# A change to a kernel

A Trainium2 kernel in raw Bass. Each change is traced through the code before it is run; then its result is given, and at the end why.

## The inputs

From the reference program:

~~~python
kernel_name = 'mk_gnn_resnorm_d1_gnn_r8_3df9fb'
_drawn_inputs = setup_inputs
def setup_inputs(seed: int=0):
    np.random.seed(seed)
    _w = jnp.asarray
    def _rec_inputs():
        import jax
        import jax.numpy as jnp
        _gk = jax.random.key(seed)
        x = -0.0006008 + 1.001 * jax.random.normal(jax.random.fold_in(_gk, 1), (6250, 128), jnp.float32)
        src = jax.random.randint(jax.random.fold_in(_gk, 2), (100000,), 0, 6250, jnp.int32)
        dst = jax.random.randint(jax.random.fold_in(_gk, 3), (100000,), 0, 6250, jnp.int32)
        _o = jnp.argsort(dst, stable=True)
        src = src[_o]
        dst = dst[_o]
        edge_attr_128 = 0.000167468 + 1.0002 * jax.random.normal(jax.random.fold_in(_gk, 11), (100000, 128), jnp.float32)
        return (x, src, dst, edge_attr_128)
    x, src, dst, edge_attr_128 = _rec_inputs()
    def _L0_gnn_setup():
        import jax, jax.numpy as jnp
        import numpy as np
        N_NODES = 2500
        N_EDGES = 40000
        D = 128
        LN_EPS = 1e-05
        key = jax.random.key(seed)
        k1, k2, k3, k4 = jax.random.split(key, 4)
        x = jax.random.normal(k1, (N_NODES, D), dtype=jnp.float32)
        edge_index = jax.random.randint(k2, (2, N_EDGES), 0, N_NODES, dtype=jnp.int64)
        edge_attr = jax.random.normal(k3, (N_EDGES, D), dtype=jnp.float32)
        W = jax.random.normal(k4, (3 * D, D), dtype=jnp.float32) / np.sqrt(3 * D)
        b = jnp.zeros((D,), dtype=jnp.float32)
        gamma = jnp.ones((D,), dtype=jnp.float32)
        beta = jnp.zeros((D,), dtype=jnp.float32)
        return {'x': x, 'edge_index': edge_index, 'edge_attr': edge_attr, 'W': W, 'b': b, 'gamma': gamma, 'beta': beta}
    _L0_gnn_all = _L0_gnn_setup()
    _L0_gnn_in = {k: v for k, v in _L0_gnn_all.items() if k in ('W', 'b', 'gamma', 'beta')}
    del _L0_gnn_all
    return {'x': x, 'src': src, 'dst': dst, 'edge_attr_128': edge_attr_128, 'L0_gnn_W': _L0_gnn_in['W'], 'L0_gnn_b': _L0_gnn_in['b'], 'L0_gnn_gamma': _L0_gnn_in['gamma'], 'L0_gnn_beta': _L0_gnn_in['beta']}
def setup_inputs(seed=0):
    import zlib
    import numpy as np
    out = dict(_drawn_inputs(seed))
    spreads = {'L0_gnn_b': (0.0, 0.1), 'L0_gnn_gamma': (1.0, 0.2), 'L0_gnn_beta': (0.0, 0.1)}
    factors = {}
    for name, (base, spread) in spreads.items():
        noise = np.random.default_rng([zlib.crc32(name.encode()), seed]).standard_normal(out[name].shape)
        drawn = base * np.exp(spread * noise) if base else spread * noise
        out[name] = jnp.asarray(drawn.astype(out[name].dtype))
    for name, factor in factors.items():
        out[name] = (out[name] * factor).astype(out[name].dtype)
    return out
~~~

## The kernel

This version passes the check below. Parts that the changes do not touch are left out, as marked.

~~~python
import concourse.bass as bass
from concourse import mybir
from contextlib import ExitStack
F32 = mybir.dt.float32
BF16 = mybir.dt.bfloat16
I32 = mybir.dt.int32
ALU = mybir.AluOpType
ACT = mybir.ActivationFunctionType
AX = mybir.AxisListType
P = 128
D = 128
LN_EPS = 1e-5
COLS = 8
GE = P * COLS
HALF = GE // 2
# ... lines 16 to 18 left out
UJ = UNIT // P
# ... lines 20 to 27 left out
WR = 3 * WN
DU = 7
DV = 8
DC = 16
def bass_gnn_resnorm(nc, x, src, dst, edge, W, b, gamma, beta, out):
# ... lines 33 to 36 left out
    NG = -(-E // GE)
    OVER = NG * GE - E
    C = NG * COLS
# ... lines 40 to 73 left out
    with ctx:
        def sb(name, shape, dt=F32):
            return ctx.enter_context(nc.sbuf_tensor(name, shape, dt))
        def sem(name):
            return ctx.enter_context(nc.semaphore(name))
        def sems(name, n):
            return [sem(f"{name}{i}") for i in range(n)]
        bank = [ctx.enter_context(nc.psum_tensor(f"bank{i}", [P, 512], F32)) for i in range(8)]
# ... lines 82 to 88 left out
        before = sb("before", [P, P], BF16)
# ... lines 90 to 96 left out
        more = sb("more", [P, NB])
        w_mean = sb("w_mean", [P, 3])
        wc = sb("wc", [P, 3, D])
# ... lines 100 to 143 left out
        sums = room[:, 0:SUMS].rearrange("p (t c) -> p t c", t=NB)
# ... lines 145 to 171 left out
        only = small[:, at2:at2 + 4 * NB].rearrange("p (c b) -> p c b", c=4)
# ... lines 173 to 189 left out
        DM = DU * DC
# ... lines 191 to 203 left out
        eT = [turn[:, h * HALF:(h + 1) * HALF] for h in range(2)]
# ... lines 205 to 212 left out
        same = prod[:].rearrange("p j b -> p (j b)").bitcast(BF16)
# ... lines 214 to 237 left out
        CH = 7
# ... lines 239 to 248 left out
        yshift = y_small[:, NB * 10:NB * 11]
        B_BANK = (6, 7, 0, 1)
        E_BANK, H_BANK, T_BANK, A_BANK, O_BANK = 1, 2, 4, 5, 7
        ranks_early = bank[0][:, 0:BK]
        ranks_ps = bank[T_BANK][:, 384:384 + BK]
        turned = bank[T_BANK][:].bitcast(BF16)[:, 0:SJ * P]
        iota_ps = bank[T_BANK][:, 256:256 + P]
        o_ps = [bank[k][:, 0:2 * ROW].rearrange("p (v c) -> p v c", v=2) for k in (O_BANK, 0)]
        s_iota = sem("iotas_made")
        s_zero = sem("pool_constants_made")
        s_const = sem("dve_constants_made")
        s_idx_in = sem("src_loaded")
        s_dst_in = sem("dst_loaded")
        s_w = sem("weights_loaded")
        s_v = sem("gamma_loaded")
        s_vb = sem("other_vectors_loaded")
        s_x = sems("x_part_loaded", 6)
        s_xl = sem("x_last_loaded")
        s_dve = sem("dve_chain")
        s_wc = sem("weights_centred")
        s_bias = sem("bias_centred")
        s_idx_f = sem("indices_as_float")
        s_idx_t = sem("indices_turned")
        s_col = sem("index_columns_read")
        s_digit = sem("block_digits_made")
        s_dcnt = sem("digits_counted")
        s_spread = sem("digit_counts_spread")
        s_tot = sem("blocks_totalled")
        s_fold = sem("fold_tables_made")
        s_cc = sem("columns_counted")
        s_ccr = sem("column_counts_copied")
        s_pc = sem("columns_of_a_group_added")
        s_pt = sem("group_counts_spread")
        s_cnt = sem("edges_counted")
        s_dup = sem("repeats_counted")
        s_cnt_r = sem("counts_read")
        s_cum = sem("counts_summed")
        s_base = sem("starts_made")
        s_win = sem("windows_found")
        s_wbc = sem("windows_turned")
        s_wi = sem("windows_known")
        s_near = sem("window_offsets_made")
        s_near_st = sem("window_offsets_stored")
        s_xt = sem("x_turned")
        s_xc = sem("xT_copied")
        s_bm = sem("b_multiplied")
        s_bhi = sem("b_high_made")
        s_br = sem("b_high_taken_off")
        s_bmid = sem("b_mid_made")
        s_brr = sem("b_mid_taken_off")
        s_blo = sem("b_low_made")
        s_tab = sems("b_stored", 4)
        s_pads = sem("pads_known")
        s_fill = sem("odd_pads_filled")
        s_l0 = sem("units_by_group_known")
        s_lt = sem("units_by_group_turned")
        s_lr = sem("unit_of_each_place_known")
        s_lb = sem("unit_of_each_place_spread")
        s_fill0 = sem("even_pads_filled")
        s_l1 = sem("list_rows_made")
        s_l2 = sem("list_rows_picked")
        s_l3 = sem("list_entries_made")
        s_l4 = sem("list_entries_turned")
        s_list = sem("list_made")
        s_am = sem("a_multiplied")
        s_ahi = sem("a_high_made")
        s_ar = sem("a_high_taken_off")
        s_amid = sem("a_mid_made")
        s_arr = sem("a_mid_taken_off")
        s_alo = sem("a_low_made")
        s_ready = sem("summing_rooms_cleared")
        s_iota_ps = sem("iota_in_psum")
        s_rbase = sem("rank_bases_made")
        s_turn = sem("pool_turns")
        e_ready = sems("e_loaded", RING)
        e_turned = sem("e_turned")
        eT_ready = sem("eT_copied")
        w_ready = sems("window_loaded", RING)
        n_ready = sems("window_offsets_loaded", RING)
        b_sum = sem("b_parts_added")
# ... lines 329 to 334 stand in the diff
        pos_ready = sem("positions_made")
        lo_ready = sem("node_numbers_staged")
        st_ready = sem("rows_staged")
        st_free = sems("rows_scattered", RING)
        dst_t = sem("dst_turned")
        dsti_ready = sem("dst_indices_made")
        b_ready = sems("b_rows_gathered", RING)
        hs_ready = sems("hs_loaded", HS_RING)
        n_sel = sem("selectors_made")
        n_selT = sem("selectors_turned")
        n_selTc = sem("selT_copied")
        n_a = sem("a_rows_selected")
        n_pre = sem("pre_made")
        n_ssq = sem("squares_summed")
        n_std = sem("std_made")
        n_rs = sem("rstd_made")
        n_msg = sem("messages_made")
        n_o = sem("messages_summed")
        n_run = sem("runs_made")
        f_gain = sem("sums_times_gain")
        f_px = sem("x_and_lift_added")
        f_eb = sem("edges_times_lift")
        f_add = sem("terms_added")
        f_st = sem("final_stats")
        f_mv = sem("final_mean_and_variance")
        f_sd = sem("final_std")
        f_sc = sem("final_scales")
        f_ya = sem("act_final_rows")
        f_yd = sem("dve_final_rows")
        f_out = sem("output_stored")
        FIRST_REPEATS = 14
        COUNT_BANK = (7, 4)
        NCC = -(-(C // DC) // 4)
        FOLD_AT, A_AT, LIST_AT = (NCC + 1) // 2, 7, 8
        RANKS_AT = LIST_AT // 2 + 6
        assert 2 * RANKS_AT <= LEAD and A_AT + NQ <= LEAD - 2 and LIST_AT + 10 <= LEAD - FETCH and FOLD_AT < LIST_AT
        U0 = 5
        U1 = (NG - 1) // RING - 1
        def below(n, d, lim):
            return isinstance(n, int) and n + d < lim
        def group_trips(eng, step):
            for g in range(RING * U0):
                step(g, g % RING, g // RING)
            with eng.Fori(U0, U1) as u:
                for k in range(RING):
                    step(u * RING + k, k, u)
            for g in range(RING * U1, NG):
                step(g, g % RING, g // RING)
        def every_group(step):
            for g in range(NG):
                step(g, g % RING, g // RING)
        def pair_of(g, h):
            s = 2 * g + h - LEAD
            return s, s % HS_RING, s // HS_RING * 2, s // HS_RING
        def pair_trips(eng, step):
            whole = FUSED // HS_RING
            for s in range(-4, HS_RING):
                step(s, s % HS_RING, s // HS_RING * 2, s // HS_RING, lambda lag, s=s: s + lag >= 0)
            with eng.Fori(1, whole) as i:
                for c in range(HS_RING):
                    step(i * HS_RING + c, c, i * 2, i, lambda lag: True)
            for s in range(whole * HS_RING, FUSED):
                step(s, s % HS_RING, s // HS_RING * 2, s // HS_RING, lambda lag: True)
        def drain_trips(eng, n_trips, step):
            first = LOOPED // PAIRS
            for s in range(FUSED, LOOPED):
                step(s, s % HS_RING, s // HS_RING * 2, None, lambda lag: True)
            with eng.Fori(first, n_trips + (first - 1)) as i:
                for c in range(PAIRS):
                    step(i * PAIRS + c, c, i, None, lambda lag: True)
            for t in range(-PAIRS, 3):
                step((n_trips + first) * PAIRS + t, t % PAIRS, n_trips + first + t // PAIRS, None, lambda lag, t=t: t + lag < 0)
        HS_TURN = FUSED + FETCH
        hs_first = [next(m for m in range(HS_TURN, HS_TURN + PAIRS) if m % PAIRS == k) for k in range(PAIRS)]
        hs_base = [len(range(k, HS_TURN, HS_RING)) - hs_first[k] // PAIRS for k in range(PAIRS)]
        def hs_at(s, c, q, r, lag):
            if isinstance(s, int):
                m = s + lag
                if m < HS_TURN:
                    return m % HS_RING, m // HS_RING + 1
# ... lines 415 to 446 left out
        def _(sp):
# ... lines 448 to 560 left out
            for c in range(NCH):
                lo, hi = c * CH, (c + 1) * CH
# ... lines 563 to 567 left out
                if c < NCH - 1:
                    sp.dma_start(out_v[:, lo:hi, :], y2[:, lo:hi, :]).then_inc(f_out, 16)
                else:
                    sp.dma_start(out_v[:, lo:hi - 1, :], y2[:, lo:hi - 1, :]).then_inc(f_out, 16)
# ... lines 572 to 635 left out
        def _(pe):
            pe.wait_ge(s_const, 1)
            pe.wait_ge(s_iota, 12)
            def turn_indices(v, banks):
                for j in range(COLS):
                    o = bank[banks[j // 4]][:, 0:4 * NG].rearrange("p (j g) -> p j g", j=4)
                    mm = pe.transpose(o[:, j % 4, :], idx_f[:, v, j // 4 * HALF + j % 4:(j // 4 + 1) * HALF:4], ident[0:NG, 0:NG])
                return mm
            def x_turn(q):
# ... lines 645 to 651 left out
                for t in range(n):
                    mm = pe.transpose(bank[4 + q % 2][:, t * P:(t + 1) * P], x_in[:, 4 * q + t, :], ident[:])
                mm.then_inc(s_xt, 1)
            def b_mult(q):
# ... lines 656 to 659 left out
                for t in range(n):
                    mm = pe.matmul(bank[B_BANK[q % 4]][:, t * D:(t + 1) * D], xT[:, (4 * q + t) * P:(4 * q + t + 1) * P], wc[:, 1, :],
                                   start=(t == 0), stop=False, skip_group_check=True)
                mm.then_inc(s_bm, 1)
            def b_minus_high(q):
                n = min(4, NB - 4 * q)
                pe.wait_ge(s_bhi, q + 1)
                pe.matmul(bank[B_BANK[q % 4]][:, 0:n * D], minus_bf[:], b_st[:, q % 4, 0:n, 0, :], start=False, stop=False,
                          skip_group_check=True).then_inc(s_br, 1)
            def b_minus_mid(q):
                n = min(4, NB - 4 * q)
                pe.wait_ge(s_bmid, q + 1)
                pe.matmul(bank[B_BANK[q % 4]][:, 0:n * D], minus_bf[:], b_st[:, q % 4, 0:n, 1, :], start=False, stop=True,
                          skip_group_check=True).then_inc(s_brr, 1)
            def count_digits():
                pe.wait_ge(s_digit, 1)
                pe.wait_ge(s_col, 1)
                for t in range(C // DC):
                    mm = pe.matmul(bank[2][0:DM, 0:DV * DC], from_u[:, t, :, :].rearrange("p u c -> p (u c)"), has_v[:, :, t * DC:(t + 1) * DC],
                                   start=(t == 0), stop=(t == C // DC - 1))
                mm.then_inc(s_dcnt, 1)
            def count_columns(i):
# ... lines 682 to 684 left out
                for t in range(4 * i, min(4 * i + 4, C // DC)):
                    mm = pe.matmul(o[:, t % 4 * DV * DC:(t % 4 + 1) * DV * DC], from_u[:, t, :, :].rearrange("p u c -> p (u c)"),
                                   has_v[:, :, t * DC:(t + 1) * DC], start=True, stop=True)
                mm.then_inc(s_cc, 1)
            def add_columns():
                pe.wait_ge(s_ccr, NCC)
                pe.wait_ge(s_fold, 1)
                for c in range(DC):
                    mm = pe.matmul(bank[O_BANK][0:2 * DU, 0:C // DC * DV], fold[:, c, :, :].rearrange("p o u -> p (o u)"),
                                   by_col[:, :, :, c], start=(c == 0), stop=(c == DC - 1))
                mm.then_inc(s_pc, 1)
            def count_groups():
                pe.wait_ge(s_pt, 1)
                for v in range(DV):
                    mm = pe.matmul(bank[T_BANK][0:NG, v:DU * DV:DV], by_pair[:, v, :, :].rearrange("p t o -> p (t o)"), u_of,
                                   start=True, stop=True)
                mm.then_inc(s_cnt, 1)
# ... lines 702 to 730 left out
            pe.matmul(ranks_early, ones_f[0:1, :], start[0:1, :], start=True, stop=False, skip_group_check=True)
            def ranks(g, k):
                pe.wait_ge(hot_made, g + 1)
                if not below(g, 0, 1):
                    pe.wait_ge(rank_read, g)
                    for j in range(COLS):
                        pe.matmul(ranks_early, not_before[:], hot[slot(k, -1)][:, j, :], start=False, stop=False, skip_group_check=True)
                for j in range(COLS):
                    mm = pe.matmul(ranks_early, before[:], hot[k][:, j, :], start=False, stop=(j == COLS - 1), skip_group_check=True)
                mm.then_inc(rank_mm, 1)
            def ranks_from_base(g, k):
# ... lines 742 to 746 left out
                pe.matmul(ranks_ps, ident[0:NG, g:g + 1].to_broadcast([NG, P]), cum[0:NG, :], start=True, stop=False, skip_group_check=True)
                for j in range(COLS):
                    mm = pe.matmul(ranks_ps, before[:], hot[k][:, j, :], start=False, stop=(j == COLS - 1), skip_group_check=True)
                mm.then_inc(rank_mm, 1)
            def turn_edges(g, k, u, h):
# ... lines 752 to 754 left out
                    pe.wait_ge(eT_ready, 2 * g + h)
                for t in range(4):
                    j = 4 * h + t
                    mm = pe.transpose(bank[E_BANK][:, t * P:(t + 1) * P], e_sb[:, k, j * D:(j + 1) * D], ident[:])
                mm.then_inc(e_turned, 1)
            def a_mult(q):
                n = min(4, NB - 4 * q)
                if q == 0:
                    pe.wait_ge(s_bias, 1)
                    pe.wait_ge(s_dup, 1)
                if q >= 2:
                    pe.wait_ge(s_alo, q - 1)
                for t in range(n):
                    pe.matmul(bank[A_BANK + q % 2][:, t * D:(t + 1) * D], xT[:, (4 * q + t) * P:(4 * q + t + 1) * P], wc[:, 0, :],
                              start=(t == 0), stop=False, skip_group_check=True)
                pe.matmul(bank[A_BANK + q % 2][:, 0:n * D].rearrange("p (t d) -> p t d", t=n), ones_f[0:1, :],
                          bc[0:1, :].unsqueeze(1).to_broadcast([1, n, D]), start=False, stop=False, skip_group_check=True).then_inc(s_am, 1)
            def a_minus_high(q):
                n = min(4, NB - 4 * q)
                pe.wait_ge(s_ahi, q + 1)
                pe.matmul(bank[A_BANK + q % 2][:, 0:n * D], minus_bf[:], tabA[:, 4 * q:4 * q + n, 0, :], start=False, stop=False,
                          skip_group_check=True).then_inc(s_ar, 1)
            def a_minus_mid(q):
                n = min(4, NB - 4 * q)
                pe.wait_ge(s_amid, q + 1)
                pe.matmul(bank[A_BANK + q % 2][:, 0:n * D], minus_bf[:], tabA[:, 4 * q:4 * q + n, 1, :], start=False, stop=True,
                          skip_group_check=True).then_inc(s_arr, 1)
            def turn_units():
                pe.wait_ge(s_l0, 1)
                pe.matmul(bank[T_BANK][0:1, 0:NR], t_now, ident[0:NR, 0:NR], start=True, stop=True).then_inc(s_lt, 1)
            def spread_places():
                pe.wait_ge(s_lr, 1)
                pe.matmul(bank[T_BANK][:, 0:NLIST], ones_f[0:1, :], r_row, start=True, stop=True)
                for c in range(4):
                    mm = pe.matmul(bank[O_BANK][:, c:c + 1], r_row[:, c * P:(c + 1) * P], ones_f[0:1, 0:1], start=True, stop=True)
                mm.then_inc(s_lb, 1)
            def pick_rows():
                pe.wait_ge(s_l1, 1)
                for c in range(4):
                    mm = pe.matmul(bank[T_BANK][:, c * 2 * NB:(c + 1) * 2 * NB], chosen[:, c * P:(c + 1) * P], put, start=True, stop=True)
                mm.then_inc(s_l2, 1)
            def turn_entries():
                pe.wait_ge(s_l3, 1)
                for v in range(2):
                    for c in range(4):
                        mm = pe.matmul(bank[(T_BANK, O_BANK)[v]][0:1, c * P:(c + 1) * P], ent[:, v, c:c + 1], ident[:], start=True, stop=True)
                mm.then_inc(s_l4, 1)
            regs = [pe.alloc_register(f"pe_blk{v}") for v in range(2)]
            def sum_tile(s, c, jj, fused=False):
                kk, o = sel_at(s, c, -2, fused), o_ps[o_at(s, c, -2)]
                if jj == 0:
                    pe.wait_ge(n_msg, s - 1)
                    if not below(s, -3, 1):
                        pe.wait_ge(n_run, 2 * (s - 3))
                mm = pe.matmul(o[:, jj // UJ, :], sel[kk][:, jj, :], msg_room[:, o_at(s, c, -2), jj, :],
                               start=(jj % UJ == 0), stop=(jj % UJ == UJ - 1))
                if jj == SJ - 1:
                    mm.then_inc(n_o, 1)
            def sum_pair(s, c):
                for jj in range(SJ):
                    sum_tile(s, c, jj)
            def turn_selectors(s, c, fused=False):
                pe.wait_ge(n_sel, s + 2)
                if not below(s, 1, 1):
                    pe.wait_ge(n_selTc, s + 1)
                for j in range(SJ):
                    mm = pe.transpose(turned[:, j * P:(j + 1) * P], sel_top[sel_at(s, c, 1, fused)][:, j, :], ident_bf[:])
                mm.then_inc(n_selT, 1)
            def select_tile(s, c, at, jj):
                b2 = (c + 1) % 2
                if jj == 0:
                    pe.wait_ge(n_selTc, s + 2)
                    if not below(s, 1, 2):
                        pe.wait_ge(n_pre, s)
                for part in range(3):
                    mm = pe.matmul(bank[A_BANK + b2][:, jj * D:(jj + 1) * D], selT[b2][:, jj * P:(jj + 1) * P],
                                   tabA[:, bass.ds(at[jj // UJ], 1), part, :], start=(part == 0), stop=(part == 2))
                if jj == SJ - 1:
                    mm.then_inc(n_a, 1)
            def select_a(s, c, at):
# ... lines 835 to 853 stand in the diff
                    for t in range(4):
                        pick_t = hot_dT[k % 2][0:WR, (4 * h + t) * P:(4 * h + t + 1) * P]
                        mm = pe.matmul(bank[H_BANK + h][:, t * D:(t + 1) * D], pick_t, win[0:WR, k, h, :], start=False, stop=(t == 3),
                                       skip_group_check=True)
                    mm.then_inc(h_done, 1)
                ranks(0, 0)
                def step(g, k, u):
                    for h in range(2):
                        s, c, q, r = pair_of(g, h)
                        if not below(s, 1, 0):
                            if below(s, 0, 0):
                                pe.wait_ge(s_list, 1)
                                pe.wait_ge(s_alo, NQ)
                            at = entry(pe, regs, blk_i, s + 1, NB - 1)
                        summing, selecting = not below(s, -2, 0), not below(s, 1, 0)
                        if g > 0:
                            turn_edges(g, k, u, h)
                        elif h == 0:
                            first_edges(0)
                            first_edges(1)
                        t = 2 * g + h
                        if A_AT < t <= A_AT + NQ:
                            a_minus_high(t - A_AT - 1)
                        if summing:
                            for jj in range(SJ):
                                sum_tile(s, c, jj, True)
                        if selecting:
                            pe.wait_ge(n_sel, s + 2)
                        if h == 0 and g + 1 < RANKS_AT:
                            ranks(g + 1, slot(k, 1))
                        elif h == 0 and g + 1 < NG:
                            ranks_from_base(g + 1, slot(k, 1))
                        if selecting:
                            turn_selectors(s, c, True)
                        edges_times_w(g, k, h)
                        if selecting:
                            select_a(s, c, at)
                        for i in range(2 * t, min(2 * t + 2, NCC)):
                            count_columns(i)
                        if t == FOLD_AT:
                            add_columns()
                        if t == FOLD_AT + 1:
                            count_groups()
                        if t == LIST_AT + 1:
                            sum_counts()
                        if t == LIST_AT + 3:
                            turn_units()
                        if t == LIST_AT + 5:
                            spread_places()
                        if t == LIST_AT + 7:
                            pick_rows()
                        if t == LIST_AT + 9:
                            turn_entries()
                        if A_AT < t <= A_AT + NQ:
                            a_minus_mid(t - A_AT - 1)
                        if A_AT <= t < A_AT + NQ:
                            a_mult(t - A_AT)
                every_group(step)
            with pe.Else():
                pe.wait_ge(s_idx_f, 2)
                pe.wait_ge(s_col, 1)
                turn_indices(1, (2, 3)).then_inc(dst_t, 1)
                for i in range(NCC):
                    count_columns(i)
                add_columns()
                count_groups()
                sum_counts()
                turn_units()
                spread_places()
                pick_rows()
                turn_entries()
                for q in range(NQ):
                    a_mult(q)
                    a_minus_high(q)
                    a_minus_mid(q)
                ranks(0, 0)
                def step(g, k, u):
                    for h in range(2):
                        turn_edges(g, k, u, h)
                        if h == 0 and not (isinstance(g, int) and g == NG - 1):
# ... lines 934 to 939 left out
                        for t in range(4):
                            mm = pe.matmul(bank[H_BANK + h][:, t * D:(t + 1) * D], eT[h][:, t * P:(t + 1) * P], wc[:, 2, :],
                                           start=True, stop=True)
                        mm.then_inc(h_done, 1)
# ... lines 944 to 964 left out
            for c in range(NCH):
                lo, mid, hi = c * CH, c * CH + 4, (c + 1) * CH
# ... lines 967 to 969 left out
                pe.matmul(first[:], ident[:], x_in[:, lo:mid, :], start=True, stop=False)
                pe.matmul(second[:, 0:(hi - mid) * D], ident[:], x_in[:, mid:hi, :], start=True, stop=False)
                pe.wait_ge(f_eb, c + 1)
                pe.matmul(first[:], ident[:], y2[:, lo:mid, :], start=False, stop=True)
                pe.matmul(second[:, 0:(hi - mid) * D], ident[:], y2[:, mid:hi, :], start=False, stop=True).then_inc(f_px, 1)
        @block.scalar
        def _(act):
# ... lines 977 to 1010 left out
            def copy_edges(g, h):
# ... lines 1012 to 1014 left out
                nc.scalar.copy(eT[h], bank[E_BANK][:]).then_inc(eT_ready, 1)
            def stage_rows(g, k, h):
                act.wait_ge(h_done, 2 * g + h + 1)
                nc.scalar.copy(stage[:, k, 4 * h:4 * h + 4, 0:D],
                               bank[H_BANK + h][:].rearrange("p (t d) -> p t d", t=4)).then_inc(st_ready, 1)
# ... lines 1020 to 1104 left out
            for c in range(NCH + STD_LAG):
# ... lines 1106 to 1110 left out
                if d >= 0:
                    act.wait_ge(f_mv, d + 1)
                    lo, hi = d * CH, (d + 1) * CH
                    nc.scalar.activation(ystd[:, lo:hi], ymv[:, lo:hi, 1], ACT.Sqrt, bias=eps[:]).then_inc(f_sd, 1)
# ... lines 1115 to 1121 left out
        def _(dve):
# ... lines 1123 to 1144 left out
            def repeats(lo, hi):
                for d in range(1, COLS):
                    m = COLS - d
                    eq = same[:, 0:(hi - lo) * m].rearrange("p (g j) -> p g j", j=m)
                    link(nc.vector.tensor_tensor(eq, hv[:, lo:hi, d:COLS], hv[:, lo:hi, 0:m], ALU.is_equal))
                    link(nc.vector.tensor_tensor(dv[:, lo:hi, d:COLS], dv[:, lo:hi, d:COLS], eq, ALU.add))
# ... lines 1151 to 1157 left out
            for o in range(2):
                half = slice(o * COLS, (o + 1) * COLS)
# ... lines 1160 to 1167 left out
            link(nc.vector.tensor_tensor(wc[:], w_sb, w_mean[:].unsqueeze(2).to_broadcast([P, 3, D]), ALU.subtract))
# ... lines 1169 to 1171 left out
            nc.vector.tensor_tensor(wc[:], wc[:], sgn[:].unsqueeze(1).to_broadcast([P, 3, D]), ALU.mult).then_inc(s_wc, 1)
# ... lines 1173 to 1205 left out
            halves = idx_f[:, 1, :].rearrange("g (h e) -> g h e", h=2)
            nc.vector.tensor_reduce(w_high[:], halves, AX.X, ALU.max)
            link(nc.vector.tensor_reduce(w_low[:], halves, AX.X, ALU.min))
# ... lines 1209 to 1275 left out
            QUARTER = (NG - FIRST_REPEATS) // 2
            blocks_ps = bank[A_BANK][:, 0:QUARTER * COLS].rearrange("p (g j) -> p g j", j=COLS)
            def blocks_to_psum(part):
                lo = FIRST_REPEATS + part * QUARTER
                dve.wait_ge(s_blo, NQ)
                link(nc.vector.tensor_copy(blocks_ps, hv[:, lo:lo + QUARTER, :]))
            def later_repeats(part, d):
                lo = FIRST_REPEATS + part * QUARTER
                m, now = COLS - d, slice(lo, lo + QUARTER)
# ... lines 1285 to 1351 left out
            def clear_sums(i):
                lo, hi = i * NB // 4, (i + 1) * NB // 4
                nc.vector.memset(sums[:, lo:hi, :], 0.0).then_inc(s_ready, 1)
# ... lines 1355 to 1487 left out
            with dve.Else():
# ... lines 1489 to 1521 left out
                def step(g, k, u):
# ... lines 1523 to 1536 left out
                    for h in range(2):
# ... lines 1538 to 1545 left out
                        nc.vector.tensor_tensor(stage[:, k, 4 * h:4 * h + 4, 0:D],
                                                bank[H_BANK + h][:].rearrange("p (t d) -> p t d", t=4),
# ... lines 1548 to 1584 left out
            for c in range(NCH + 1):
                if c < NCH:
                    dve.wait_ge(f_px, c + 1)
                    dve.wait_ge(f_gain, c + 1)
                    for v, (lo, hi) in enumerate(((c * CH, c * CH + 4), (c * CH + 4, (c + 1) * CH))):
                        yc = y[:, lo:hi, :]
                        terms = bank[Y_BANKS[c % 2][v]][:, 0:(hi - lo) * D].rearrange("p (t d) -> p t d", t=hi - lo)
# ... lines 1592 to 1600 left out
                if c > 0:
                    lo, hi = (c - 1) * CH, c * CH
                    dve.wait_ge(f_sd, c)
                    link(nc.vector.reciprocal(yrstd[:, lo:hi], ystd[:, lo:hi]))
                    nc.vector.scalar_tensor_tensor(yshift[:, lo:hi], ymv[:, lo:hi, 0], -1.0, yrstd[:, lo:hi],
                                                   ALU.mult, ALU.mult).then_inc(f_sc, 1)
                    if c - 1 not in ACT_CHUNKS:
                        for t in range(lo, hi):
# ... lines 1609 to 1631 left out
~~~

## The check

Each version is built for the chip and then run in the instruction-level simulator with its race detector on. The run must end, and the outputs must be finite and agree with the reference within bounds. A version can fail by a data race, a semaphore race, a deadlock, NaN or inf, wrong values, a read of memory that it has not written, or a refusal by the build. The simulator fills memory that was never written with NaN and refuses most reads of bytes that still belong to an earlier tile. The race detector takes semaphore waits and drains, with what follows from them, as order. Queue order serves between TensorE's matmuls and transposes, except in the row-tile case below; on another engine it does not order a compute instruction's write after an earlier compute instruction's read, whatever the distance. It also counts as data races, when nothing orders them, two engines on one PSUM bank and 32-partition quadrant, reads included; two matmuls from different row tiles of one tiling mode into one bank and quadrant; and two Pool instructions in which different Q7 cores both read or both write the same 16 partitions, the cores being counted from each operand's start partition. A wait on an engine's compute instruction covers its earlier compute instructions. Most reads of SBUF or PSUM bytes last written under another tensor's name are refused, padding included.

## Change 1, to the kernel above

~~~diff
--- before.py
+++ after.py
@@ -329,6 +329,7 @@
         hdt_made = sem("dst_selectors_made")
         hot_made = sem("block_onehot_made")
         h_done = sem("edges_multiplied")
+        w_half = sem("half_of_features_multiplied")
         rank_mm = sem("ranks_summed")
         rank_read = sem("ranks_read")
         rank_sum = sem("ranks_reduced")
@@ -835,19 +836,25 @@
                 for jj in range(SJ):
                     select_tile(s, c, at, jj)
             with pe.If_eq(groups_without_window(pe), 0):
+                halves = [0]
+                def half_products(h):
+                    for lo in range(0, P, P // 2):
+                        rows_of = slice(lo, lo + P // 2)
+                        for t in range(4):
+                            mm = pe.matmul(bank[H_BANK + h][:, t * D:(t + 1) * D], eT[h][rows_of, t * P:(t + 1) * P], wc[rows_of, 2, :],
+                                           start=(lo == 0 and t == 0), stop=False, skip_group_check=True)
+                        mm.then_inc(w_half, 1)
+                        halves[0] += 1
+                        pe.wait_ge(w_half, halves[0])
                 def first_edges(h):
                     turn_edges(0, 0, 0, h)
                     pe.wait_ge(eT_ready, h + 1)
-                    for t in range(4):
-                        pe.matmul(bank[H_BANK + h][:, t * D:(t + 1) * D], eT[h][:, t * P:(t + 1) * P], wc[:, 2, :],
-                                  start=(t == 0), stop=False, skip_group_check=True)
+                    half_products(h)
                 def edges_times_w(g, k, h):
                     if not below(g, 0, 1):
                         pe.wait_ge(eT_ready, 2 * g + h + 1)
                         pe.wait_ge(st_ready, 2 * g + h - 1)
-                        for t in range(4):
-                            pe.matmul(bank[H_BANK + h][:, t * D:(t + 1) * D], eT[h][:, t * P:(t + 1) * P], wc[:, 2, :], start=(t == 0), stop=False,
-                                      skip_group_check=True)
+                        half_products(h)
                     if h == 0:
                         pe.wait_ge(hdt_made, g + 1)
                         pe.wait_ge(w_ready[k], g // RING * 32 + 32)
~~~

### Trace

**Step 1. Hunks in order.**
- Hunk 1 adds one semaphore, `w_half`.
- Hunk 2a adds a Python counter `halves` and `half_products(h)`. It writes `bank[H_BANK + h]` (banks 2 and 3) from `eT[h]` and `wc[:, 2, :]`, in partition slices 0:64 and 64:128, and waits on `w_half` after each slice.
- Hunk 2b replaces four K=128 matmuls with `half_products(h)` in `first_edges`.
- Hunk 2c does the same in `edges_times_w` for g > 0. The window matmuls that follow are unchanged, and so is the `pe.Else()` branch.

**Step 2. Is there a semaphore left?** The printed list holds about 110 single semaphores, counting `s_x` as 6 and `s_tab` as 4. To these come five arrays of `RING` and one of `HS_RING`. The values of the two rings are left out, but the code unrolls a Python loop over each of them. With single-digit rings the total stays under about 170, and the Trainium skill's quick reference gives 256 per NeuronCore, of which some are reserved. One more likely fits.

**Step 3. Are the operands legal?** `rows_of` is slice(0, 64), then slice(64, 128). The stationary operand `eT[h][rows_of, t*128:(t+1)*128]` is [64, 128], and the moving operand `wc[rows_of, 2, :]` is [64, 128]. Both begin at the same partition, 0 or 64. The skill's TensorE page wants the tile position to match the operands' start partitions at 0/32/64/96; 64 is in that set, and 64 rows from 64 end at 128. The output is [128, 128] F32 at columns t*128, so 4 × 128 = 512 values fill one bank exactly. Both operands are F32, as before.

**Step 4. Are the accumulation flags right?** Take h=0, bank 2.
- lo=0, t=0: `start=True` clears the written bits of all four quadrants of bank 2 and overwrites columns 0:128.
- lo=0, t=1..3: `start=False` meets clear bits and overwrites columns 128:512.
- lo=64, t=0..3: `start=(lo == 0 and t == 0)` is False and the bits are set, so each adds.

The sum over 0..63 plus the sum over 64..127 equals the old K=128 product, apart from fp32 rounding. The window matmuls have `start=False` and add on top, with `stop=(t == 3)` as before. Had start been set at lo=64, the first half would be lost; the `lo == 0` term prevents that.

**Step 5. Do the two halves race?** Slices 0:64 and 64:128 are different row tiles of one tiling mode into one bank and all its quadrants. Queue order does not serve there, and the skill's PSUM page reports an error or silently wrong sums. The question is whether an actual completion wait separates them. After t=3 of lo=0 come `mm.then_inc(w_half, 1)`, `halves[0] += 1` and `pe.wait_ge(w_half, halves[0])`. The increment sits on the matmul itself, so it fires at completion, not on a trailing nop. The four matmuls of lo=0 share one row tile, and a wait on the last covers the earlier ones. The first matmul at rows 64:128 is issued only after that wait, so the pair is ordered.

**Step 6. Do the counts hold over the loop?** The increments are +1 each and `halves` is advanced while the program is built, so every trip must be unrolled. The branch ends in `every_group(step)`, a Python `for g in range(NG)` with no `Fori`.
- g=0, h=0: `first_edges(0)` waits for 1, 2 and `first_edges(1)` for 3, 4. Then `edges_times_w(0, ...)` skips the products, since `below(0, 0, 1)` holds.
- g=1: h=0 waits for 5, 6; h=1 for 7, 8.
- g=50: h=0 waits for 4·50+1 = 201, 202; h=1 for 203, 204.
- g=97, the last (NG = ceil(100000/1024) = 98): 389 to 392.

Each wait equals the number of increments issued so far. No later increment can be in flight, because the queue stands at the wait. Only PE touches `w_half`, and nothing clears it in the printed code. One increment alone can meet each wait, and its producer precedes the wait on the same queue, so there is neither a cycle nor an ambiguous value.

**Step 7. Second half against the window matmuls.** Those read `hot_dT[k % 2][0:WR, ...]` and `win[0:WR, k, h, :]`, starting at partition 0. WN is left out, so the row-tile size of WR rows is not visible. It does not matter: the lo=64 pass also ends in its own wait, so all eight products are complete before any window matmul of any size.

**Step 8. Window matmuls against the next group's first half.** For g=1, h=0, `pe.wait_ge(st_ready, 1)` stands first. The first `st_ready` comes from `stage_rows(0, 0, 0)`, which waits `h_done` ≥ 1, and the last window matmul of bank 2 carries that increment. For g=97, h=1 the wait is 194, while the needed entry (96, 1) is number 2·96+1+1 = 194. So the earlier PE writes and the ACT read both precede the new `start=True` matmul.

**Step 9. Earlier users of banks 2 and 3 before `first_edges`.** `count_digits` writes bank 2, and transposes into (2, 3) may come before. Some lines here are left out. A result in these banks that another engine reads had to be ordered before the old K=128 write to the same banks, since the collision and data rules treated that write alike. Such a chain runs from the earlier PE completion through the reader to PE, and it covers the new K=64 write at the same place. A dead write with no reader would lean on queue order; none is visible.

**Step 10. Is `eT[h]` still held long enough?** `copy_edges` has its waits left out. The last read of `eT[h]` now completes before the window matmuls, so it also precedes `h_done` for that half. PE's wait `eT_ready >= 2*g + h + 1` still stands before the read. `wc` is not rewritten by any printed line after `s_wc`. `turn_edges` writes bank 1 only and stays clear of the new row tiles.

**Step 11. Added stalls.** The new waits depend only on PE's own matmuls, so they cannot close a cycle through ACT, DVE, Pool or SP. They delay `ranks`, `select_a` and `sum_tile` but add only order.

**Step 12. Weighing.** The riskiest new access is the rows 64:128 matmul adding into the bank that rows 0:64 has just written. `pe.wait_ge(w_half, halves[0])` inside the `lo` loop closes it, and the same line after the second pass closes the handover to the window matmuls. Flags, counts and operands are consistent. What remains is slight doubt over left-out lines and the builder's handling of F32 row tiles. The forecast is a pass.

Verdict before the run: it passes the check (chance of passing: 90 in 100).

### Result

The version passed the check.

## Why change 1 passed

A near version failed with a data race:

~~~text
PsumBankConflict: PSUM bank conflict (core 0): PE WRITE(bank2) and the earlier PE WRITE(bank2) both use PSUM bank 2, partitions 0-31, and nothing orders them: the earlier instruction is PE instruction #200 and engine PE is only synchronized with PE instructions through #196. PSUM collision: two Tensor Engine matmuls from different row tiles (stationary operands at SBUF partitions 0 and 64, tiling mode 64x128) write the same PSUM bank quadrant (partitions 0-127 and 0-127) without ordering. The PE array runs different row tiles of one tiling mode concurrently; on trn2 this is NRT error 1004 (PSUM_COLLISION) at 4 or more fp32 columns per matmul and silently wrong sums at 1-2 columns.
[cut]
~~~

From that version to this one:

~~~diff
--- before.py
+++ after.py
@@ -330,4 +330,5 @@
         hot_made = sem("block_onehot_made")
         h_done = sem("edges_multiplied")
+        w_half = sem("half_of_features_multiplied")
         rank_mm = sem("ranks_summed")
         rank_read = sem("ranks_read")
@@ -836,10 +837,14 @@
                     select_tile(s, c, at, jj)
             with pe.If_eq(groups_without_window(pe), 0):
+                halves = [0]
                 def half_products(h):
                     for lo in range(0, P, P // 2):
                         rows_of = slice(lo, lo + P // 2)
                         for t in range(4):
-                            pe.matmul(bank[H_BANK + h][:, t * D:(t + 1) * D], eT[h][rows_of, t * P:(t + 1) * P], wc[rows_of, 2, :],
-                                      start=(lo == 0 and t == 0), stop=False, skip_group_check=True)
+                            mm = pe.matmul(bank[H_BANK + h][:, t * D:(t + 1) * D], eT[h][rows_of, t * P:(t + 1) * P], wc[rows_of, 2, :],
+                                           start=(lo == 0 and t == 0), stop=False, skip_group_check=True)
+                        mm.then_inc(w_half, 1)
+                        halves[0] += 1
+                        pe.wait_ge(w_half, halves[0])
                 def first_edges(h):
                     turn_edges(0, 0, 0, h)
~~~

The easiest place to break is inside `half_products(h)`. The matmuls on `eT[h][rows_of, ...]` use rows 0:64 and then rows 64:128, and both write all 128 partitions of `bank[H_BANK + h]`. These are two row tiles of one tiling mode. The PSUM skill page says different row tiles may not access one bank at the same time, and the check does not accept queue order between them.

The near version issued both sets with no increment or wait. Its message names stationary operands at partitions 0 and 64, mode 64x128, both writing bank 2, with the earlier instruction #200 while PE was synchronized only through #196. That is likely a `lo == 0` matmul against a `lo == 64` one; the message does not give the loop trip.

Of the lines that differ, `mm.then_inc(w_half, 1)` and `pe.wait_ge(w_half, halves[0])` give the order; the others declare the semaphore, keep its count and name `mm`. The increment is on the last matmul of a half, so it fires on completion, and the wait covers the three before it. The loop is unrolled by `every_group`, so the Python count matches: 1 to 4 for g=0, up to 392 for g=97.

The sums hold because `start=(lo == 0 and t == 0)` clears the bank's written bits (not its data) once per call, before the first half overwrites. The second half then adds to the first.

The trace in hindsight. The forecast was right. Step 5 decided it, with step 6 for the counts. Recomputed: 110 single semaphores, NG = 98, waits 201 to 204 at g=50 and 389 to 392 at g=97, `st_ready` 194 at g=97, h=1. Step 9 rested on left-out lines about the earlier users of banks 2 and 3, step 10 on the hidden waits of `copy_edges`, step 2 on an assumed size of the rings, and step 3 on the unprinted dtype of `turn`. The pass settles these for the build and the check, along with the doubt in step 12 about F32 row tiles in the builder. No chip run of this version is shown.

To carry over. When a K=128 matmul is split into row slices of one tiling mode that accumulate into one PSUM bank, check that a wait on a completion increment on the last matmul of each slice, or an explicit drain, comes before the next slice starts, and that only the first matmul of the first slice sets `start`.
